# Transformer layer with causal self-attention, cross-attention and top-1 mixture of experts

A Trainium2 kernel in raw Bass, and a series of changes to it. Each change is traced through the code, then its result is given.

The kernel gives each engine its own instruction stream in one block, and semaphores order all work between them. Self-attention and cross-attention update `x_all` in SBUF; a router then picks one of 16 experts per token and gives each token a row `pos` in a list of 32 tiles of 128 rows. Gpsimd scatters the scaled rows into `xg_d`, SP loads each tile with its expert's weights, tensor, scalar and vector compute the expert, and scalar's `put_rows` stores the result into `yg_d` through two buffers counted by `yo_out[0]` and `yo_out[1]`. Gpsimd waits until both counts are 272, gathers the rows back into `xn_all`, vector adds them into `x_all`, and SP stores four blocks per `out_ready` increment.

## The inputs

The reference program's inputs, by name, type and shape:

~~~text
x: float32 [2, 1024, 256]
ctx_768: float32 [2, 154, 192]
L0_attn_Wq: float32 [256, 256]
L0_attn_bq: float32 [256]
L0_attn_Wk: float32 [256, 256]
L0_attn_bk: float32 [256]
L0_attn_Wv: float32 [256, 256]
L0_attn_bv: float32 [256]
L0_attn_Wo: float32 [256, 256]
L0_attn_bo: float32 [256]
L0_xattn_w_q: float32 [256, 1024]
L0_xattn_w_k: float32 [192, 1024]
L0_xattn_w_v: float32 [192, 1024]
L0_xattn_w_o: float32 [1024, 256]
L0_xattn_b_o: float32 [256]
L0_ffn_w_router: float32 [16, 256]
L0_ffn_gate_up_proj: float32 [16, 256, 1024]
L0_ffn_down_proj: float32 [16, 512, 256]
L0_ffn_w_gate: float32 [512, 256]
L0_ffn_w_up: float32 [512, 256]
L0_ffn_w_down: float32 [256, 512]
~~~

## The kernel

This version passes the check below. Parts that the changes do not touch are left out, as marked.

~~~python
from contextlib import ExitStack
import numpy as np
import concourse.bass as bass
from concourse import mybir
F32 = mybir.dt.float32
BF16 = mybir.dt.bfloat16
U32 = mybir.dt.uint32
I32 = mybir.dt.int32
ALU = mybir.AluOpType
ACT = mybir.ActivationFunctionType
AX = mybir.AxisListType
P = 128
B, S, C = 2, 1024, 256
CB = 4
CT = CB * P
NCH = B * S // CT
FC = C // P
NBLK = B * S // P
EPS = 1e-5
NEG = -1.0e30
H, HD = 16, 16
GH = 4
NG = B * H // GH
VW = 32
SELF_SCALE = HD ** -0.5
Q_PART = (0, 0, 0, 1, 1, 2)
K_PART = (0, 1, 2, 0, 1, 0)
NPROD = len(Q_PART)
RUNS = ((0, 3), (3, 2), (5, 1))
KROWS = NPROD * HD
KROWS_M = KROWS + 3
QB = S // P
STEPS = [(qc, kb) for qc in range(S // CT) for kb in [*range(qc * CB, (qc + 1) * CB), *range(qc * CB)]]
NST = len(STEPS)
UNITS = [(h, qb) for h in range(GH) for qb in (0,1,2,3,4,5,6,7)]
NU = len(UNITS)
UNITS_AT = {2: 4, 3: 4, 4: 4, 5: 4, 6: 4, 7: 4, 8: 4, 9: 4}
UNIT_STEPS = list(UNITS_AT)
assert sum(UNITS_AT.values()) == NU
SPLIT_STEP = UNIT_STEPS[-1] + 1
TURN_STEP = (CB + 1, 1)
TURNS = NU + 3
P_SLOTS, S_SLOTS = 8, 3
XH, XD = 16, 64
SK, CD = 154, 192
CK = CD // 2
PAIRS = XH // 2
PK = 2 * SK
KC = 103
NKC = 3
XI = XH * XD
XSCALE = XD ** -0.5
XU = PAIRS * CB
T_LAG, PV_LAG = 3, 5
E, F = 16, 512
FF = F // P
WS = 4
NT = 32
def bcast_rows(v):
    return v.rearrange("(o n) -> o n", o=1).to_broadcast((P, v.shape[0]))
def build(nc, x, ctxT, wq, bq, wk, bk, wv, bv, wo, bo, wqx, wkx, wvx, wox, box, wr, wgu, wdn, wsg, wsu, wsd, out):
    parts_d = nc.dram_tensor("qk_parts", (3, 2, B, C, S), BF16, kind="Internal").ap()
    vx_d = nc.dram_tensor("cross_values", (B, SK, XI), F32, kind="Internal").ap()
    xg_d = nc.dram_tensor("expert_rows_in", (NT * P, C), F32, kind="Internal").ap()
    yg_d = nc.dram_tensor("expert_rows_out", (NT * P, C), F32, kind="Internal").ap()
    with ExitStack() as ctx:
        def sb(name, shape, dt=F32, where=ctx):
            return where.enter_context(nc.sbuf_tensor(name, shape, dt))
        def sem(name):
            return ctx.enter_context(nc.semaphore(name))
        x_all = sb("x_all", [P, NBLK, C])
        ident = sb("ident", [P, P])
        identb = sb("identb", [P, P], BF16)
# ... lines 74 to 76 left out
        onesb = sb("onesb", [P, P], BF16)
        xn_all = sb("xn_all", [P, NBLK, C])
        stats = sb("stats", [P, CB, 6])
        mv = sb("mv", [P, CB, 2])
# ... lines 81 to 87 left out
        wr_s = sb("wr_s", [P, FC, E])
        zeros = sb("zeros", [P, C])
        with ExitStack() as attn:
            y_tok = sb("y_tok", [P, NG // 2, QB, 2 * GH * HD], F32, attn)
# ... lines 92 to 132 left out
        with ExitStack() as moe:
# ... lines 134 to 144 left out
            steps128 = sb("steps128", [P, NBLK], F32, moe)
            over = sb("over", [P, E, NBLK], F32, moe)
            tiles = sb("tiles", [P, E], F32, moe)
            ones_e = sb("ones_e", [P, E], F32, moe)
            ends = sb("ends", [P, E], F32, moe)
            base_t = sb("base", [P, E], F32, moe)
            posf = sb("posf", [P, NBLK], F32, moe)
            pos = sb("pos", [P, NBLK], U32, moe)
            tno = sb("tno", [1, NT], F32, moe)
            passed = sb("passed", [1, NT, E], F32, moe)
            eotf = sb("eotf", [1, NT], F32, moe)
            eot = sb("eot", [1, NT], I32, moe)
            act_s = [sb(f"act{s}", [P, FF, P], F32, moe) for s in range(2)]
            hT = [sb(f"hT{s}", [P, FF, P], F32, moe) for s in range(2)]
            yo = [sb(f"yo{s}", [P, C], F32, moe) for s in range(2)]
            xgT = [sb(f"xgT{s}", [P, FC, P], F32, moe) for s in range(2)]
            xg = [sb(f"xg{s}", [P, C], F32, moe) for s in range(WS)]
            wgu_s = [sb(f"wgu{s}", [P, FC, 2 * F], F32, moe) for s in range(WS)]
            wdn_s = [sb(f"wdn{s}", [P, FF, C], F32, moe) for s in range(WS)]
        ps = ctx.enter_context(nc.psum_tensor("ps", [P, 8, 512], F32))
        passed_wait = {e: sem(f"passed_{e}") for e in ("dve", "pool", "pe")}
        def wait_apart(eng, name, which, value):
            eng.wait_ge(which, value)
            eng.sem_inc(passed_wait[name], 1)
        class Use:
            def __init__(self, n, slot):
                self.n, self.slot = n, slot
        def use_before(j):
            return Use(j, j % 2)
        def units_of(k):
            first = sum(n for kk, n in UNITS_AT.items() if kk < k)
            return range(first, first + UNITS_AT[k])
        def use_of(g, s, what, u=0, last=False):
            before_out = units_of(TURN_STEP[0])[-1] + 1
            j = {"unit": u + (u >= before_out), "out0": before_out, "max": NU + 1, "out1": NU + 2}[what]
            if last:
                j = {"out0": 0, "out1": 1}[what]
            return Use(g * TURNS + (NU + 1 + j), (NU + 1 + s * TURNS + j) % 2)
        MT_ALL = NU + 1 + (NG - 1) * TURNS + 2 + 2
        class Chain:
            def __init__(self, eng, name):
                self.eng, self.sem, self.base, self.n = eng, sem(name), 0, 0
            def add(self, ins):
                ins.then_inc(self.sem, 1)
                self.n += 1
            def wait(self):
                self.eng.wait_ge(self.sem, self.base + self.n)
            def wait_apart(self, name):
                wait_apart(self.eng, name, self.sem, self.base + self.n)
            def turn(self, i, per):
                self.start, self.per = self.base + self.n, per
                self.base, self.n = i * per + self.start, 0
            def turned(self, turns):
                assert self.n == self.per, (self.n, self.per)
                self.base, self.n = self.start + turns * self.per, 0
# ... lines 200 to 202 left out
        in_cross, in_shared = sem("in_cross"), sem("in_shared")
        zero_rows = sem("zero_rows")
        kx_ready, kx_act, kx_dve = sem("kx_ready"), sem("kx_act"), sem("kx_dve")
        vc_ready, vc_act, vc_dve, vc_out = sem("vc_ready"), sem("vc_act"), sem("vc_dve"), sem("vc_out")
# ... lines 207 to 224 left out
        sx_ready, mx_ready, ex_ready, px_ready = sem("sx_ready"), sem("mx_ready"), sem("ex_ready"), sem("px_ready")
        tx_ready, tx_act, tx_dve = sem("tx_ready"), sem("tx_act"), sem("tx_dve")
        ox_ready, ox_act, ox_dve = sem("ox_ready"), sem("ox_act"), sem("ox_dve")
        wox_done, x2_ready, xn3_ready, lg_ready = sem("wox_done"), sem("x2_ready"), sem("xn3_ready"), sem("lg_ready")
        mxl_ready, exp_ready, oh_ready, rank_ready, tno_ready = sem("mxl_ready"), sem("exp_ready"), sem("oh_ready"), sem("rank_ready"), sem("tno_ready")
        xs_ready, pos_ready, eot_ready, scattered = sem("xs_ready"), sem("pos_ready"), sem("eot_ready"), sem("scattered")
        gs_ready, us_ready, gs_silu, hs_ready, us_taken, ds_ready, ds_taken = (sem(n) for n in ("gs_ready", "us_ready", "gs_silu", "hs_ready", "us_taken", "ds_ready", "ds_taken"))
        w_in = [sem(f"w_in{s}") for s in range(WS)]
        xg_in = [sem(f"xg_in{s}") for s in range(WS)]
        te_ready, xgT_ready, ge_ready, ue_ready, silu_ready, he_ready, de_ready, yo_ready = (sem(n) for n in ("te_ready", "xgT_ready", "ge_ready", "ue_ready", "silu_ready", "he_ready", "de_ready", "yo_ready"))
        yo_out = [sem(f"yo_out{s}") for s in range(2)]
        gathered = [sem(f"gathered{n}") for n in range(4)]
        out_ready, stored = sem("out_ready"), sem("stored")
        block = ctx.enter_context(nc.Block())
        @block.sync
        def _(sp):
            def rows(w):
                return w.rearrange("(t p) n -> p t n", p=P)
            def load_context_and_weights():
                sp.dma_start(ctx_s[:], ctxT.rearrange("(t p) n -> p t n", p=CK)).then_inc(in_ctx, 16)
                sp.dma_start(wkx_s[:], wkx.rearrange("(t p) n -> p t n", p=CK)).then_inc(in_ctx, 16)
                sp.dma_start(wvx_s[:], wvx.rearrange("(t p) n -> p t n", p=CK)).then_inc(in_ctx, 16)
                sp.dma_start(x_all[:], x.rearrange("b (k p) c -> p (b k) c", p=P)).then_inc(in_x, 16)
                for n, w in enumerate((wq, wk, wv)):
                    sp.dma_start(wqkv[:, :, n, :], rows(w)).then_inc(in_qkv, 16)
                for n, b_ in enumerate((bq, bk)):
                    sp.dma_start(bqk[:, 2 * n:2 * n + 2], b_.rearrange("(t p) -> p t", p=P), allow_slow_non_contiguous=True).then_inc(in_qkv, 16)
                sp.dma_start(bv_s[:], bcast_rows(bv)).then_inc(in_qkv, 16)
                sp.dma_start(bo_s[:], bcast_rows(bo)).then_inc(in_rest, 16)
                sp.dma_start(box_s[:], bcast_rows(box)).then_inc(in_rest, 16)
                sp.dma_start(wo_s[:], rows(wo)).then_inc(in_rest, 16)
                sp.dma_start(wr_s[:], rows(wr)).then_inc(in_rest, 16)
                sp.wait_ge(ready_zero, 1)
                for t in range(NT):
                    sp.dma_start(xg_d[t * P:(t + 1) * P, :], zeros[:]).then_inc(zero_rows, 16)
            def store_parts(b, cc):
                c = b * 2 + cc
                for j, (ready, done) in enumerate(((hi_ready, hi_out), (mid_ready, mid_out), (lo_ready, lo_out))):
                    for qk in range(2):
                        dst = parts_d[j, qk, bass.ds(b, 1), :, bass.ds(cc * CT, CT)].rearrange("o (m p) t -> p (o m) t", p=P)
                        if qk == 0:
                            sp.wait_ge(ready, c + 1)
                        sp.dma_start(dst, qp[:, j, 2 * qk:2 * qk + 2, :]).then_inc(done, 16)
            def load_stacks(g, s):
                for part, st, qk in ((Q_PART, qst, 0), (K_PART, kst, 1)):
                    for j, n in RUNS:
                        if qk == 0:
                            src = parts_d[part[j]:part[j] + 1, qk].to_broadcast((n, B, C, S))
                        else:
                            src = parts_d[part[j]:part[j] + n, qk]
                        src = src.rearrange("a b (g d h) t -> a (b g) d (h t)", h=GH, d=HD)[:, bass.ds(g, 1)]
                        sp.dma_start(st[s][HD * j:HD * (j + n), :, :].rearrange("p h t -> p (h t)"),
                                     src.rearrange("a o d n -> a (o d) n")).then_inc(q_in[s], 16)
            def load_shift(g, s):
                sp.wait_ge(shift_ready, g + 1)
                for j in range(3):
                    sp.dma_start(qst[s][KROWS + j:KROWS + j + 1, :, :].rearrange("o h (b q) -> o (h b) q", q=P),
                                 nmp[:, j, :]).then_inc(shift_in[s], 16)
# ... lines 283 to 325 left out
            def load_tile(t, s):
                e = sp.value_load(eot[0:1, bass.ds(t, 1)], min_val=0, max_val=E - 1)
                row = sp.snap(t)
                sp.dma_start(xg[s][:], xg_d.rearrange("(t p) c -> t p c", p=P)[bass.ds(row, 1)].rearrange("o p c -> (o p) c")).then_inc(xg_in[s], 16)
                sp.dma_start(wgu_s[s][:], wgu[bass.ds(e, 1)].rearrange("o (t p) n -> p (o t) n", p=P)).then_inc(w_in[s], 16)
                sp.dma_start(wdn_s[s][:], wdn[bass.ds(e, 1)].rearrange("o (t p) n -> p (o t) n", p=P)).then_inc(w_in[s], 16)
            for s in range(WS):
                load_tile(s, s)
            with sp.Fori(1, NT // WS) as i:
                for s in range(WS):
                    sp.wait_ge(de_ready, i * WS + (s + 1 - WS))
                    load_tile(i * WS + s, s)
            for n in range(4):
                sp.wait_ge(out_ready, n + 1)
                sp.dma_start(out.rearrange("b (k p) c -> p (b k) c", p=P)[:, 4 * n:4 * n + 4, :], x_all[:, 4 * n:4 * n + 4, :]).then_inc(stored, 16)
            sp.wait_ge(stored, 64)
        @block.gpsimd
        def _(pool):
            chain = Chain(pool, "pool_chain")
            def do(ins):
                chain.add(ins)
                chain.wait()
            def tri(t, op, fill, base=0):
                return pool.affine_select(out=t[:], in_=t[:], compare_op=op, fill=fill, base=base,
                                          pattern=[[-1, P]], channel_multiplier=1)
            def powers(ready, done, turn):
                wait_apart(pool, "pool", ready, turn + 1)
                do(pool.tensor_scalar(vpe[:], mv[:, :, 1], EPS, None, ALU.add))
                pool.tensor_tensor(rstd[:], vpe[:], mhalf[:], ALU.pow).then_inc(done, 1)
            do(pool.memset(zeros[:], 0.0))
            pool.sem_inc(ready_zero, 1)
            do(pool.memset(ident[:], 0.0))
# ... lines 358 to 364 left out
            with pool.Fori(0, NCH) as c:
                chain.turn(c, 1)
                powers(var_ready, rstd_ready, c)
            chain.turned(NCH)
            do(pool.memset(maskq[:], 0.0))
            do(tri(maskq, ALU.is_ge, NEG))
            do(pool.memset(maskk[:], NEG))
            do(tri(maskk, ALU.is_gt, 0.0))
            do(pool.memset(before[:], 0.0))
            do(tri(before, ALU.is_ge, 1.0))
# ... lines 375 to 384 left out
            for k in range(NBLK):
                ins = pool.tensor_tensor(x_all[:, k, :], x_all[:, k, :], bo_s[:], ALU.add)
                chain.add(ins)
            chain.wait()
            pool.sem_inc(bo_added, 1)
            def copy_values(g, s):
                src = v_all[:].rearrange("p b g k n -> p (b g) k n")[:, bass.ds(g, 1)].rearrange("p o k (h d) -> p (o k) h d", h=GH)
                pool.tensor_copy(vp[s][:, :, :, 0:HD], src).then_inc(vp_ready[s], 1)
# ... lines 393 to 402 left out
            for c in range(NCH):
                powers(var2_ready, rstd2_ready, c)
                pool.wait_ge(xn2_ready, c + 1)
                for k in range(c * CB, c * CB + CB):
                    chain.add(pool.tensor_tensor(x_all[:, k, :], x_all[:, k, :], box_s[:], ALU.add))
                chain.wait()
                pool.sem_inc(box_added, 1)
            with pool.Fori(0, NCH) as c:
                chain.turn(c, 1)
                powers(var2_ready, rstd2_ready, c + NCH)
            chain.turned(NCH)
            pool.wait_ge(ox_act, NCH * PAIRS // 2)
            pool.wait_ge(ox_dve, NCH * PAIRS // 2)
            do(pool.iota(em99[:], [[1, E]], base=-99, channel_multiplier=0, allow_small_or_imprecise_dtypes=True))
            do(pool.iota(steps128[:], [[P, NBLK]], base=0, channel_multiplier=0, allow_small_or_imprecise_dtypes=True))
            do(pool.iota(tno[:], [[1, NT]], base=0, channel_multiplier=0, allow_small_or_imprecise_dtypes=True))
            do(pool.memset(ones_e[:], 1.0))
            pool.sem_inc(tno_ready, 1)
            pool.wait_ge(zero_rows, 16 * NT)
            pool.wait_ge(pos_ready, 1)
            for k in range(NBLK):
                pool.wait_ge(xs_ready, k + 1)
                pool.indirect_dma_start(out=xg_d, out_offset=bass.IndirectOffsetOnAxis(ap=pos[:, k:k + 1], axis=0),
                                        in_=xn_all[:, k, :], in_offset=None).then_inc(scattered, 16)
            pool.wait_ge(scattered, 16 * NBLK)
            for s in range(2):
                pool.wait_ge(yo_out[s], 16 * (NT // 2 + 1))
            for k in range(NBLK):
                pool.indirect_dma_start(out=xn_all[:, k, :], out_offset=None, in_=yg_d,
                                        in_offset=bass.IndirectOffsetOnAxis(ap=pos[:, k:k + 1], axis=0)).then_inc(gathered[k // 4], 16)
        @block.scalar
        def _(act):
            act.sem_inc(p_ready, S_SLOTS)
            act.sem_inc(qk_taken, 1)
            act.wait_ge(ready_zero, 2)
            for m in range(PAIRS):
                act.wait_ge(kx_ready, m + 1)
                act.copy(kx[0:XD, :, m, 0:SK], ps[0:XD, m % 4, 0:B * SK].rearrange("p (b k) -> p b k", b=B)).then_inc(kx_act, 1)
            for n in range(0, 8, 2):
                act.wait_ge(vc_ready, n + 1)
                act.copy(vtmp[:, n // 4, n // 2 % 2, 0:512], ps[0:SK // 2, 4 + n % 4, :]).then_inc(vc_act, 1)
            act.wait_ge(in_qkv, 96)
            act.wait_ge(vc_out, 16)
# ... lines 446 to 457 left out
            def exps(g, k):
                qc, kb = STEPS[k]
                n = (qc + 1) * CT - max(qc * CT, kb * P)
                act.wait_ge(pv_done, g * NST + (k + 1))
                for h in range(GH):
                    v = k * GH + h
                    act.wait_ge(s_ready, g * (NST * GH) + (v + 1))
                    act.activation(probs[:, v % P_SLOTS, 0:n], ps[:, 4 + v % S_SLOTS, 0:n], ACT.Exp, scale=SELF_SCALE).then_inc(p_ready, 1)
# ... lines 466 to 468 left out
            def copy_output(g, qc):
                act.wait_ge(pv_done, g * NST + ((CB, NST)[qc] + 2))
                act.copy(osb[:, qc, :], ps[:, 7, :]).then_inc(o_copied, 1)
            def steps_from_2(g):
                for k in range(2, NST):
                    exps(g, k)
                    if k == CB:
                        copy_output(g, 0)
# ... lines 477 to 519 left out
            def copy_turned(c):
                act.wait_ge(t3_ready, c + 1)
                act.copy(xnT_all[:, :, c * CT:(c + 1) * CT], ps[:, 4 + c % 2 * 2:6 + c % 2 * 2, :]).then_inc(xnT3_ready, 1)
            def silu_shared(c):
                for m in range(FF):
                    act.wait_ge(gs_ready, c * FF + (m + 1))
                    act.wait_ge(hs_ready, c * FF + (m + 1))
                    act.activation(sgl[:], ps[:, 2, :], ACT.Silu).then_inc(gs_silu, 1)
            for c in range(NCH - 1):
                copy_turned(c)
            silu_shared(0)
            copy_turned(NCH - 1)
            silu_shared(1)
            act.wait_ge(mxl_ready, 1)
            act.activation(emx[:], mx[:], ACT.Exp, scale=-1.0).then_inc(exp_ready, 1)
            with act.Fori(2, NCH) as c:
                silu_shared(c)
            for s in range(2):
                act.sem_inc(yo_out[s], 16)
            def put_rows(t, s, i1):
                act.wait_ge(de_ready, t + 1)
                act.wait_ge(yo_out[s], i1 * 16)
                act.copy(yo[s][:], ps[:, 6 + s, 0:C]).then_inc(yo_ready, 1)
                dst = yg_d.rearrange("(t p) c -> t p c", p=P)[bass.ds(t, 1)].rearrange("o p c -> (o p) c")
                act.wait_ge(yo_ready, t + 1)
                act.dma_start(dst, yo[s][:]).then_inc(yo_out[s], 16)
            def silu(t, s):
                act.wait_ge(ge_ready, t + 1)
                act.activation(act_s[s][:], ps[:, 2 + 2 * s, :].rearrange("p (f q) -> p f q", f=FF), ACT.Silu).then_inc(silu_ready, 1)
            silu(0, 0)
            with act.Fori(0, NT // 2 - 1) as i:
                silu(i * 2 + 1, 1)
                put_rows(i * 2, 0, i + 1)
                silu(i * 2 + 2, 0)
                put_rows(i * 2 + 1, 1, i + 1)
            silu(NT - 1, 1)
            put_rows(NT - 2, 0, NT // 2)
            put_rows(NT - 1, 1, NT // 2)
        @block.tensor
        def _(pe):
            def mm(out_, lhsT, rhs, start, stop):
                return pe.matmul(out_, lhsT, rhs, start=start, stop=stop, skip_group_check=True)
# ... lines 562 to 577 left out
            def turn_rows(src, bank, done):
                for k in range(CB):
                    for f in range(FC):
                        ins = pe.transpose(ps[:, bank + f, k * P:(k + 1) * P], src(k, f), ident[:])
                ins.then_inc(done, 1)
# ... lines 583 to 588 left out
            for c in range(NCH):
                pe.wait_ge(xn_ready, c + 1)
                turn_rows(lambda k, f: xn_all[:, c * CB + k, f * P:(f + 1) * P], 0, t1_ready)
                pe.wait_ge(xnT_ready, c + 1)
                pe.wait_ge(qk_taken, c + 1)
# ... lines 594 to 613 left out
            def turn_max(use):
                pe.wait_ge(m_taken, use.n + 2)
                pe.transpose(ps[:, 2 * use.slot, 0:P], nmax[:], ident[:]).then_inc(m_ready, 1)
            def turn_output(use, g, qc):
                pe.wait_ge(o_copied, g * 2 + (qc + 2))
                pe.wait_ge(m_taken, use.n + 1)
                for k in range(CB):
                    ins = pe.transpose(ps[:, 2 * use.slot, k * P:(k + 1) * P], osb[:, qc, k * P:(k + 1) * P], ident[:])
                ins.then_inc(m_ready, 1)
# ... lines 623 to 654 left out
            def first_steps(g, s, i1):
                pe.wait_ge(vp_ready[s], i1)
                pe.wait_ge(shift_in[s], i1 * 48)
                scores(g, s, 0)
# ... lines 659 to 664 left out
                        def some(h):
                            for u in units[len(units) * h // GH:len(units) * (h + 1) // GH]:
                                max_unit(use_of(g, s, "unit", u), 1 - s, u)
# ... lines 668 to 675 left out
            def turn_group(g, s, next_i1):
                steps_from_2(g, s, next_i1)
                first_steps(g + 1, 1 - s, next_i1)
                values(g, s, NST - 1)
                scores(g + 1, 1 - s, 1)
                turn_output(use_of(g, s, "out1"), g, 1)
                values(g + 1, 1 - s, 0)
# ... lines 683 to 695 left out
            def project(c):
                pe.wait_ge(yT_ready, c + 1)
                for k in range(CB):
                    for f in range(FC):
                        ins = mm(ps[:, 2 + c % 2 * 2 + k // 2, k % 2 * C:(k % 2 + 1) * C], yT[c % 2][:, f, k * P:(k + 1) * P], wo_s[:, f, :], f == 0, f == FC - 1)
                ins.then_inc(wo_done, 1)
            def turn_normed(c):
                pe.wait_ge(xn2_ready, c + 1)
                if c >= 1:
                    pe.wait_ge(xnT2_ready, c)
                turn_rows(lambda k, f: xn_all[:, c * CB + k, f * P:(f + 1) * P], 6, t2_ready)
            for c in range(NCH):
                b, qb = c // 2, c % 2 * CB
# ... lines 709 to 763 left out
            def turn_for_moe(c):
                pe.wait_ge(xn3_ready, c + 1)
                if c >= 2:
                    pe.wait_ge(xnT3_ready, c - 1)
                turn_rows(lambda k, f: xn_all[:, c * CB + k, f * P:(f + 1) * P], 4 + c % 2 * 2, t3_ready)
            def shared_expert(c):
                for m in range(FF):
# ... lines 771 to 778 left out
                pe.wait_ge(us_taken, c * FF + (FF + 1))
                pe.wait_ge(ds_taken, c + 1)
                for k in range(CB):
                    for m in range(FF):
# ... lines 783 to 799 left out
            for k in range(NBLK - 1):
                n = NBLK - 1 - k
                mm(ps[:, 0, (k + 1) * E:NBLK * E], onesb[:], onehotb[:, k:k + 1, :].to_broadcast((P, n, E)), False, k == NBLK - 2)
            for k in range(NBLK):
                ins = mm(ps[:, 1, 0:E], onesb[:], onehotb[:, k, :], k == 0, k == NBLK - 1)
# ... lines 805 to 807 left out
            def turn_tile(t, s, i1):
                pe.wait_ge(xg_in[s], i1 * 16)
                for f in range(FC):
                    ins = pe.transpose(ps[:, s % 2, f * P:(f + 1) * P], xg[s][:, f * P:(f + 1) * P], ident[:])
                ins.then_inc(te_ready, 1)
            def gate_up(t, s, i1):
                pe.wait_ge(w_in[s], i1 * 32)
                pe.wait_ge(xgT_ready, t + 1)
                for half, done in ((0, ge_ready), (1, ue_ready)):
                    for m in range(FF):
                        for f in range(FC):
                            ins = mm(ps[:, 2 + 2 * (s % 2) + half, m * P:(m + 1) * P], wgu_s[s][:, f, half * F + m * P:half * F + (m + 1) * P],
                                     xgT[s % 2][:, f, :], f == 0, f == FC - 1)
                    ins.then_inc(done, 1)
            def down(t, s):
                pe.wait_ge(he_ready, t + 1)
                for m in range(FF):
                    ins = mm(ps[:, 6 + s % 2, 0:C], hT[s % 2][:, m, :], wdn_s[s][:, m, :], m == 0, m == FF - 1)
                ins.then_inc(de_ready, 1)
            pe.wait_ge(ds_taken, NCH + 1)
            turn_tile(0, 0, 1)
            gate_up(0, 0, 1)
            turn_tile(1, 1, 1)
            def tile(t, s, i):
                gate_up(t + 1, (s + 1) % WS, i + 1 + (s + 1) // WS)
                down(t, s)
                turn_tile(t + 2, (s + 2) % WS, i + 1 + (s + 2) // WS)
            with pe.Fori(0, NT // WS - 1) as i:
                for s in range(WS):
                    tile(i * WS + s, s, i)
            i = NT // WS - 1
            for s in range(WS - 2):
                tile(i * WS + s, s, i)
            gate_up(NT - 1, WS - 1, NT // WS)
            down(NT - 2, WS - 2)
            down(NT - 1, WS - 1)
        @block.vector
        def _(dve):
            chain = Chain(dve, "dve_chain")
            def do(ins):
                chain.add(ins)
                chain.wait()
            def norm(block_of, out_of, var, rst, done, turn):
                for k in range(CB):
                    ins = dve.bn_stats(stats[:, k, :], block_of(k))
                    chain.add(ins)
                chain.wait_apart("dve")
                for k in range(CB):
                    ins = dve.bn_aggr(mv[:, k, :], stats[:, k, :])
                ins.then_inc(var, 1)
                dve.wait_ge(rst, turn + 1)
                for k in range(CB):
                    for o in out_of(k):
                        ins = dve.tensor_scalar(o, block_of(k), mv[:, k, 0:1], rstd[:, k:k + 1], ALU.subtract, ALU.mult)
                ins.then_inc(done, 1)
            dve.sem_inc(v_taken, 1)
# ... lines 864 to 876 left out
            with dve.Fori(0, NCH) as c:
                chain.turn(c, CB)
                norm(lambda k: x_all[:, bass.ds(c * CB + k, 1), :].rearrange("p o c -> p (o c)"),
                     lambda k: [xn_all[:, bass.ds(c * CB + k, 1), :].rearrange("p o c -> p (o c)")],
                     var_ready, rstd_ready, xn_ready, c)
            chain.turned(NCH)
            dve.wait_ge(in_qkv, 96)
            with dve.Fori(0, B) as b:
                with dve.Fori(0, S // CT) as cc:
                    c = b * 2 + cc
                    dve.wait_ge(hi_ready, c + 1)
                    chain.turn(c, 1)
                    do(dve.tensor_tensor(qr[:], qf[:], qp[:, 0], ALU.subtract))
                    dve.sem_inc(qf_free, 1)
# ... lines 891 to 896 left out
                    for k in range(CB):
                        ins = dve.tensor_tensor(v_all[:, bass.ds(b, 1), :, bass.ds(cc * CB + k, 1), :].rearrange("p o g q n -> p (o g) (q n)"),
                                                ps[:, 6 + k // 2, k % 2 * C:(k % 2 + 1) * C].rearrange("p (g n) -> p g n", g=GH),
                                                bv_s[:].rearrange("p (g n) -> p g n", g=GH), ALU.add)
                    ins.then_inc(v_taken, 1)
                    dve.wait_ge(lo_ready, c + 1)
            chain.turned(NCH)
            def take_max(use, u):
                h, qb = UNITS[u]
                keys = (qb + 1) * P
                slot = 2 * use.slot
                dve.wait_ge(m_ready, use.n + 1)
                dve.tensor_reduce(nmax[:, h * QB + qb:h * QB + qb + 1], ps[:, slot:slot + 2, :].rearrange("p a n -> p (a n)")[:, 0:keys], AX.X, ALU.max,
                                  negate=True).then_inc(m_taken, 1)
            def split_max(use):
                dve.wait_ge(m_ready, use.n + 1)
                t = ps[0:NU, 2 * use.slot, 0:P]
                do(dve.tensor_copy(nmp[:, 0, :], t))
                dve.tensor_tensor(nmr[:], t, nmp[:, 0, :], ALU.subtract).then_inc(m_taken, 1)
                dve.wait_ge(m_taken, use.n + 3)
                do(dve.tensor_copy(nmp[:, 1, :], nmr[:]))
                dve.tensor_tensor(nmp[:, 2, :], nmr[:], nmp[:, 1, :], ALU.subtract).then_inc(shift_ready, 1)
            def take_output(use, i, s, qc):
                dve.wait_ge(m_ready, use.n + 1)
                o = ps[:, 2 * use.slot, :].rearrange("p (k h w) -> p k h w", k=CB, h=GH)
                do(dve.reciprocal(rsum[:, qc], o[:, :, :, HD:HD + 1]))
                dst = y_tok[:, bass.ds(i, 1), qc * CB:(qc + 1) * CB, s * GH * HD:(s + 1) * GH * HD].rearrange("p o k (h d) -> p (o k) h d", h=GH)
                dve.tensor_tensor(dst, o[:, :, :, 0:HD], rsum[:, qc].to_broadcast((P, CB, GH, HD)), ALU.mult).then_inc(m_taken, 1)
            def steps_from_2(i, s, lookahead):
                g = i * 2 + s
                for k in range(2, NST):
                    if lookahead and k in UNIT_STEPS:
                        for u in units_of(k):
                            take_max(use_of(g, s, "unit", u), u)
                    if lookahead and k == SPLIT_STEP:
                        split_max(use_of(g, s, "max"))
                    if k == TURN_STEP[0]:
                        take_output(use_of(g, s, "out0", last=not lookahead), i, s, 0)
# ... lines 935 to 937 left out
            with dve.Fori(0, NG // 2 - 1) as i:
                chain.turn(i, 8)
                for s in range(2):
                    steps_from_2(i, s, True)
                    take_output(use_of(i * 2 + s, s, "out1"), i, s, 1)
            chain.turned(NG // 2 - 1)
            i = NG // 2 - 1
            steps_from_2(i, 0, True)
# ... lines 946 to 949 left out
            for c in range(NCH):
                dve.wait_ge(wo_done, c + 1)
                xc = x_all[:, c * CB:(c + 1) * CB, :]
                do(dve.tensor_tensor(xc, xc, ps[:, 2 + c % 2 * 2:4 + c % 2 * 2, :].rearrange("p a (k c) -> p (a k) c", k=2), ALU.add))
                norm(lambda k: x_all[:, c * CB + k, :], lambda k: [xn_all[:, c * CB + k, :]], var2_ready, rstd2_ready, xn2_ready, c)
            dve.wait_ge(vx_free, 1)
            with dve.Fori(0, NCH) as c:
                chain.turn(c, CB + 1 + XU)
                def rows(k):
                    return x_all[:, bass.ds(c * CB + k, 1), :].rearrange("p o c -> p (o c)")
                xc = x_all[:, bass.ds(c * CB, CB), :]
                for u in range(XU + PV_LAG + 2):
                    w = u - T_LAG - 1
# ... lines 963 to 968 left out
                    if u < XU:
                        dve.wait_ge(sx_ready, c * XU + (u + 1))
                        dve.tensor_reduce(nmx[:, u % 4, :], ps[:, (0, 1, 4, 5)[u % 4], 0:PK].rearrange("p (h k) -> p h k", h=2), AX.X, ALU.max,
                                          negate=True).then_inc(mx_ready, 1)
                    w = u - 1
                    if 0 <= w < XU:
                        dve.wait_ge(ex_ready, c * XU + (w + 1))
                        do(dve.reciprocal(rsx[:, w % 4, :], smx[:, w % 4, :]))
                        for h in range(2):
                            pp = px[:, w % 4, SK * h:SK * h + SK]
                            ins = dve.tensor_scalar(pp, pp, rsx[:, w % 4, h:h + 1], None, ALU.mult)
                        ins.then_inc(px_ready, 1)
                    w = u - PV_LAG - 1
# ... lines 982 to 985 left out
                dve.wait_ge(box_added, c + 1)
                chain.add(dve.tensor_tensor(xc, xc, ps[:, 0:2, :].rearrange("p a (k c) -> p (a k) c", k=2), ALU.add))
                chain.wait_apart("dve")
                dve.sem_inc(x2_ready, 1)
                norm(rows, lambda k: [xn_all[:, bass.ds(c * CB + k, 1), :].rearrange("p o c -> p (o c)")],
                     var2_ready, rstd2_ready, xn3_ready, c + NCH)
            chain.turned(NCH)
            dve.sem_inc(hs_ready, 1)
            dve.sem_inc(us_taken, 1)
            dve.sem_inc(ds_taken, 1)
            dve.sem_inc(gs_silu, 1)
            def gate_shared(c):
                for m in range(FF):
                    dve.wait_ge(gs_silu, c * FF + (m + 2))
                    dve.wait_ge(us_ready, c * FF + (m + 1))
                    dve.tensor_tensor(shT[:, m, :], sgl[:], ps[:, 3, :], ALU.mult).then_inc(us_taken, 1)
                    dve.wait_ge(us_taken, c * FF + (m + 2))
                    dve.sem_inc(hs_ready, 1)
                dve.wait_ge(ds_ready, c + 1)
                xc = x_all[:, bass.ds(c * CB, CB), :]
                do(dve.tensor_tensor(xc, xc, ps[:, 4:6, :].rearrange("p a (k c) -> p (a k) c", k=2), ALU.add))
                dve.sem_inc(ds_taken, 1)
            gate_shared(0)
            dve.wait_ge(tno_ready, 1)
# ... lines 1010 to 1012 left out
            def per_block(t):
                return t[:].rearrange("p (k o) -> p k o", o=1).to_broadcast(shape)
            def per_expert(t):
                return t[:].rearrange("p (o e) -> p o e", o=1).to_broadcast(shape)
            dve.tensor_reduce(mx[:], lg_all[:], AX.X, ALU.max).then_inc(mxl_ready, 1)
            dve.wait_ge(mxl_ready, 1)
            do(dve.tensor_tensor(cand[:], lg_all[:], per_block(mx), ALU.is_ge))
            do(dve.tensor_tensor(cand[:], cand[:], per_expert(em99), ALU.mult))
            do(dve.tensor_reduce(pick[:], cand[:], AX.X, ALU.min))
            do(dve.tensor_tensor(onehot[:], per_expert(em99), per_block(pick), ALU.is_equal))
            dve.tensor_copy(onehotb[:], onehot[:]).then_inc(oh_ready, 1)
            gate_shared(1)
            dve.wait_ge(rank_ready, 1)
            do(dve.tensor_tensor(over[:], ps[:, 1, 0:E].rearrange("p (e o) -> p e o", o=1).to_broadcast((P, E, NBLK)),
                                 steps128[:].rearrange("p (o k) -> p o k", o=1).to_broadcast((P, E, NBLK)), ALU.is_gt))
            do(dve.tensor_reduce(tiles[:], over[:], AX.X, ALU.add))
            do(dve.tensor_tensor_scan(ends[:], ones_e[:], tiles[:], 0.0, ALU.mult, ALU.add))
            do(dve.tensor_tensor(passed[:], ends[0:1, :].rearrange("p (o e) -> p o e", o=1).to_broadcast((1, NT, E)),
                                 tno[:].rearrange("p (t o) -> p t o", o=1).to_broadcast((1, NT, E)), ALU.is_le))
            do(dve.tensor_reduce(eotf[:], passed[:], AX.X, ALU.add))
            do(dve.tensor_scalar(eotf[:], eotf[:], float(E - 1), None, ALU.min))
            dve.tensor_copy(eot[:], eotf[:]).then_inc(eot_ready, 1)
            do(dve.tensor_tensor(base_t[:], ends[:], tiles[:], ALU.subtract))
            do(dve.tensor_scalar(base_t[:], base_t[:], float(P), None, ALU.mult))
            do(dve.tensor_tensor(cand[:], ps[:, 0, 0:NBLK * E].rearrange("p (k e) -> p k e", e=E), per_expert(base_t), ALU.add))
            do(dve.tensor_tensor(cand[:], cand[:], onehot[:], ALU.mult))
            do(dve.tensor_reduce(posf[:], cand[:], AX.X, ALU.add))
            dve.tensor_copy(pos[:], posf[:]).then_inc(pos_ready, 1)
            dve.wait_ge(exp_ready, 1)
            do(dve.tensor_scalar(score[:], emx[:], 1.0, None, ALU.add))
            do(dve.reciprocal(score[:], score[:]))
            for k in range(NBLK):
                dve.tensor_scalar(xn_all[:, k, :], xn_all[:, k, :], score[:, k:k + 1], None, ALU.mult).then_inc(xs_ready, 1)
            with dve.Fori(0, NCH - 2) as i:
                chain.turn(i, 1)
                gate_shared(i + 2)
            chain.turned(NCH - 2)
            def take_rows(t, s):
                dve.wait_ge(te_ready, t + 1)
                dve.tensor_copy(xgT[s][:], ps[:, s, 0:C].rearrange("p (f q) -> p f q", f=FC)).then_inc(xgT_ready, 1)
            def gated(t, s):
                dve.wait_ge(silu_ready, t + 1)
                dve.wait_ge(ue_ready, t + 1)
                dve.tensor_tensor(hT[s][:], act_s[s][:], ps[:, 3 + 2 * s, :].rearrange("p (f q) -> p f q", f=FF), ALU.mult).then_inc(he_ready, 1)
            take_rows(0, 0)
            gated(0, 0)
            take_rows(1, 1)
            with dve.Fori(0, NT // 2 - 1) as i:
                gated(i * 2 + 1, 1)
                take_rows(i * 2 + 2, 0)
                gated(i * 2 + 2, 0)
                take_rows(i * 2 + 3, 1)
            gated(NT - 1, 1)
            for n in range(4):
                dve.wait_ge(gathered[n], 64)
                xc = x_all[:, 4 * n:4 * n + 4, :]
                dve.tensor_tensor(xc, xc, xn_all[:, 4 * n:4 * n + 4, :], ALU.add).then_inc(out_ready, 1)
_OUT = ("out_dram", (B, S, C))
def kernel(**inputs):
    import concourse.bacc as bacc
    from concourse.bass_utils import run_bass_kernel_spmd
    def a(name):
        return np.asarray(inputs[name])
    def by_group(w):
        return w.reshape(-1, H // GH, GH, HD).swapaxes(-1, -2).reshape(w.shape)
    arrays = {
        "x": a("x"), "ctxT": a("ctx_768").transpose(2, 0, 1).reshape(CD, B * SK),
        "wq": by_group(a("L0_attn_Wq")), "bq": by_group(a("L0_attn_bq")),
        "wk": by_group(a("L0_attn_Wk")), "bk": by_group(a("L0_attn_bk")),
        "wv": a("L0_attn_Wv"), "bv": a("L0_attn_bv"), "wo": a("L0_attn_Wo"), "bo": a("L0_attn_bo"),
        "wqx": a("L0_xattn_w_q"), "wkx": a("L0_xattn_w_k"), "wvx": a("L0_xattn_w_v"), "wox": a("L0_xattn_w_o"), "box": a("L0_xattn_b_o"),
        "wr": a("L0_ffn_w_router").T, "wgu": a("L0_ffn_gate_up_proj"), "wdn": a("L0_ffn_down_proj"),
        "wsg": a("L0_ffn_w_gate").T, "wsu": a("L0_ffn_w_up").T, "wsd": a("L0_ffn_w_down").T,
    }
    arrays = {k: np.ascontiguousarray(v) for k, v in arrays.items()}
    nc = bacc.Bacc("TRN2", target_bir_lowering=False, num_devices=1)
    aps = {k: nc.dram_tensor(k + "_dram", v.shape, mybir.dt.from_np(v.dtype), kind="ExternalInput").ap() for k, v in arrays.items()}
    out = nc.dram_tensor(_OUT[0], _OUT[1], F32, kind="ExternalOutput").ap()
    build(nc, **aps, out=out)
    r = run_bass_kernel_spmd(nc, [{k + "_dram": v for k, v in arrays.items()}], core_ids=[0])
    return np.asarray(r.results[0][_OUT[0]])
~~~

## The check

Each version is built for the chip and then run in the instruction-level simulator with its race detector on. The run must end, and the outputs must be finite and agree with the reference within bounds. A version can fail by a data race (a PSUM bank conflict among them), a semaphore race, a deadlock, NaN or inf, wrong values, a read of memory that it has not written, or a refusal by the build. The simulator fills memory that was never written with NaN and refuses most reads of bytes that still belong to an earlier tile.

## Change 1, to the kernel above

~~~diff
--- before.py
+++ after.py
@@ -154,6 +154,9 @@
             passed = sb("passed", [1, NT, E], F32, moe)
             eotf = sb("eotf", [1, NT], F32, moe)
             eot = sb("eot", [1, NT], I32, moe)
+            used = sb("used", [1, NT], F32, moe)
+            usedn = sb("usedn", [1, 2], F32, moe)
+            filled = sb("filled", [1, 2], I32, moe)
             act_s = [sb(f"act{s}", [P, FF, P], F32, moe) for s in range(2)]
             hT = [sb(f"hT{s}", [P, FF, P], F32, moe) for s in range(2)]
             yo = [sb(f"yo{s}", [P, C], F32, moe) for s in range(2)]
@@ -234,6 +237,7 @@
         te_ready, xgT_ready, ge_ready, ue_ready, silu_ready, he_ready, de_ready, yo_ready = (sem(n) for n in ("te_ready", "xgT_ready", "ge_ready", "ue_ready", "silu_ready", "he_ready", "de_ready", "yo_ready"))
         yo_out = [sem(f"yo_out{s}") for s in range(2)]
         gathered = [sem(f"gathered{n}") for n in range(4)]
+        filled_ready = sem("filled_ready")
         out_ready, stored = sem("out_ready"), sem("stored")
         block = ctx.enter_context(nc.Block())
         @block.sync
@@ -257,6 +261,8 @@
                 sp.wait_ge(ready_zero, 1)
                 for t in range(NT):
                     sp.dma_start(xg_d[t * P:(t + 1) * P, :], zeros[:]).then_inc(zero_rows, 16)
+                for t in range(E, NT):
+                    sp.dma_start(yg_d[t * P:(t + 1) * P, :], zeros[:]).then_inc(zero_rows, 16)
             def store_parts(b, cc):
                 c = b * 2 + cc
                 for j, (ready, done) in enumerate(((hi_ready, hi_out), (mid_ready, mid_out), (lo_ready, lo_out))):
@@ -418,15 +424,17 @@
             do(pool.iota(tno[:], [[1, NT]], base=0, channel_multiplier=0, allow_small_or_imprecise_dtypes=True))
             do(pool.memset(ones_e[:], 1.0))
             pool.sem_inc(tno_ready, 1)
-            pool.wait_ge(zero_rows, 16 * NT)
+            pool.wait_ge(zero_rows, 16 * (2 * NT - E))
             pool.wait_ge(pos_ready, 1)
             for k in range(NBLK):
                 pool.wait_ge(xs_ready, k + 1)
                 pool.indirect_dma_start(out=xg_d, out_offset=bass.IndirectOffsetOnAxis(ap=pos[:, k:k + 1], axis=0),
                                         in_=xn_all[:, k, :], in_offset=None).then_inc(scattered, 16)
+            pool.wait_ge(filled_ready, 1)
             pool.wait_ge(scattered, 16 * NBLK)
+            counts = [pool.value_load(filled[0:1, s:s + 1], min_val=16 * (E // 2 + 1), max_val=16 * (NT // 2 + 1)) for s in range(2)]
             for s in range(2):
-                pool.wait_ge(yo_out[s], 16 * (NT // 2 + 1))
+                wait_apart(pool, "pool", yo_out[s], counts[s])
             for k in range(NBLK):
                 pool.indirect_dma_start(out=xn_all[:, k, :], out_offset=None, in_=yg_d,
                                         in_offset=bass.IndirectOffsetOnAxis(ap=pos[:, k:k + 1], axis=0)).then_inc(gathered[k // 4], 16)
@@ -536,6 +544,7 @@
                 silu_shared(c)
             for s in range(2):
                 act.sem_inc(yo_out[s], 16)
+            act.wait_ge(zero_rows, 16 * (2 * NT - E))
             def put_rows(t, s, i1):
                 act.wait_ge(de_ready, t + 1)
                 act.wait_ge(yo_out[s], i1 * 16)
@@ -1038,6 +1047,10 @@
             do(dve.tensor_tensor(cand[:], cand[:], onehot[:], ALU.mult))
             do(dve.tensor_reduce(posf[:], cand[:], AX.X, ALU.add))
             dve.tensor_copy(pos[:], posf[:]).then_inc(pos_ready, 1)
+            do(dve.tensor_tensor(used[:], ends[0:1, E - 1:E].to_broadcast((1, NT)), tno[:], ALU.is_gt))
+            do(dve.tensor_reduce(usedn[:], used[:].rearrange("o (i s) -> o s i", s=2), AX.X, ALU.add))
+            do(dve.tensor_scalar(usedn[:], usedn[:], 16.0, 16.0, ALU.mult, ALU.add))
+            dve.tensor_copy(filled[:], usedn[:]).then_inc(filled_ready, 1)
             dve.wait_ge(exp_ready, 1)
             do(dve.tensor_scalar(score[:], emx[:], 1.0, None, ALU.add))
             do(dve.reciprocal(score[:], score[:]))
~~~

The change zeroes the `yg_d` rows of tiles `E` to `NT - 1`, makes `put_rows` follow that zeroing, and starts the gathers at `yo_out` counts computed from the tiles in use. Two things are to be checked: whether `yo_out[s]` at `counts[s]` means that every `yg_d` row named by `pos` has landed, and whether `put_rows` stores still in flight touch no row the gathers read.

`put_rows` waits `yo_out[s]` at `i1 * 16` before it refills `yo[s]`, so one store per semaphore is in flight, and `16 * (n + 1)` means that the first `n` stores of that parity have landed. `counts[s]` is 16 times the used tiles of parity `s`, plus 16. `pos` stays below 128 times `ends[E - 1]`, so every row named by it has landed.

Stores still in flight go to tiles from `ends[E - 1]` upward, which no gather reads. The 48 zero stores give 768 = `16 * (2 * NT - E)`, and scalar waits for that before its first `put_rows`.

The end of the program decides. Each `yo_out[s]` climbs to 16 + 16 * 16 = 272. 2048 tokens over 16 experts fill 16 to 31 tiles, so `counts[1]` is at most 256, and `counts[0]` is 272 only with 31 tiles. Scalar's largest wait is 256, and SP ends on `stored`. With 30 tiles or fewer neither final increment has an engine ordered after it. The values in `out` do not depend on those stores, but their increments race with the program's end.

Verdict: it fails with a semaphore race.

Result: the version failed with a semaphore race.

~~~text
SemaphoreRace: The program ends on core 0 but no engine of the core is ordered after these semaphore increments. Wait for each on core 0 before the program ends (a plain Pool drain also waits for Pool's own DMAs):
  semaphore $210 yo_out0: Activation (I-1718) (incremented it to 272)
  semaphore $211 yo_out1: Activation (I-1723) (incremented it to 272)
~~~

## Change 2, to the kernel above

~~~diff
--- before.py
+++ after.py
@@ -430,6 +430,14 @@
             for k in range(NBLK):
                 pool.indirect_dma_start(out=xn_all[:, k, :], out_offset=None, in_=yg_d,
                                         in_offset=bass.IndirectOffsetOnAxis(ap=pos[:, k:k + 1], axis=0)).then_inc(gathered[k // 4], 16)
+            pool.wait_ge(ds_taken, NCH + 1)
+            for n in range(4):
+                pool.wait_ge(gathered[n], 64)
+                for k in range(4 * n, 4 * n + 4):
+                    ins = pool.tensor_tensor(x_all[:, k, :], x_all[:, k, :], xn_all[:, k, :], ALU.add)
+                    chain.add(ins)
+                chain.wait()
+                pool.sem_inc(out_ready, 1)
         @block.scalar
         def _(act):
             act.sem_inc(p_ready, S_SLOTS)
~~~

The change adds to the gpsimd block, after the gathers, a loop that adds `xn_all` into `x_all` and increments `out_ready`. Two things are to be checked: whether each block of `xn_all` is added into `x_all` exactly once across all engines, and whether `out_ready` at `n + 1` means that the four blocks SP then stores are final and no engine is still writing them.

Vector still ends with its own loop: for each `n` it waits `gathered[n]` at 64 and adds four blocks of `xn_all` into `x_all`. The new gpsimd loop waits for the same 64 and adds the same four blocks one by one. Every block is therefore added twice.

The two additions are also unordered. `ds_taken` at `NCH + 1` = 5 puts gpsimd after the last `gate_shared`, and `yo_out` at 272 puts it after `gated(NT - 1, 1)`; neither reaches vector's final loop. `gathered[0]` is incremented by the gathers alone. Once it is 64, vector can add into blocks 0 to 3 while gpsimd may still have later gathers to issue; gpsimd then reads block 0 of `x_all` with nothing ordering it after that vector write. This is a data race.

`out_ready` is the second fault: it receives 8 increments against SP's waits of 1 to 4, so a store can leave while the other engine still writes. The racing read of `x_all` is met first, because it precedes gpsimd's first increment there.

Verdict: it fails with a data race.

Result: the version failed with a data race.

~~~text
RaceCondition: Single-core race (core 0)
READ(x_all) without proper synchronization with prior op WRITE(x_all) which is DVE instruction #1227, but this READ is only synchronized with DVE instructions through #1226.
Prior Instruction I-6274 : DVE TensorTensor wait:S[gathered0]>=64 out=[dt.float32@x_all_set:[[4096, 128], [1, 1024]]] in=[dt.float32@x_all_set:[[4096, 128], [1, 1024]], dt.float32@xn_all_set:[[4096, 128], [1, 1024]]] op=AluOpType.add  update:S[out_ready]++1
Current Instruction I-828 :  PL TensorTensor wait:S[gathered0]>=64 out=[dt.float32@x_all_set:[[4096, 128], [1, 256]]] in=[dt.float32@x_all_set:[[4096, 128], [1, 256]], dt.float32@xn_all_set:[[4096, 128], [1, 256]]] op=AluOpType.add  update:S[pool_chain]++1
~~~

## Change 3, to the kernel above

~~~diff
--- before.py
+++ after.py
@@ -154,6 +154,9 @@
             passed = sb("passed", [1, NT, E], F32, moe)
             eotf = sb("eotf", [1, NT], F32, moe)
             eot = sb("eot", [1, NT], I32, moe)
+            used = sb("used", [1, NT], F32, moe)
+            usedn = sb("usedn", [1, 2], F32, moe)
+            filled = sb("filled", [1, 2], I32, moe)
             act_s = [sb(f"act{s}", [P, FF, P], F32, moe) for s in range(2)]
             hT = [sb(f"hT{s}", [P, FF, P], F32, moe) for s in range(2)]
             yo = [sb(f"yo{s}", [P, C], F32, moe) for s in range(2)]
@@ -234,6 +237,7 @@
         te_ready, xgT_ready, ge_ready, ue_ready, silu_ready, he_ready, de_ready, yo_ready = (sem(n) for n in ("te_ready", "xgT_ready", "ge_ready", "ue_ready", "silu_ready", "he_ready", "de_ready", "yo_ready"))
         yo_out = [sem(f"yo_out{s}") for s in range(2)]
         gathered = [sem(f"gathered{n}") for n in range(4)]
+        filled_ready = sem("filled_ready")
         out_ready, stored = sem("out_ready"), sem("stored")
         block = ctx.enter_context(nc.Block())
         @block.sync
@@ -257,6 +261,8 @@
                 sp.wait_ge(ready_zero, 1)
                 for t in range(NT):
                     sp.dma_start(xg_d[t * P:(t + 1) * P, :], zeros[:]).then_inc(zero_rows, 16)
+                for t in range(E, NT):
+                    sp.dma_start(yg_d[t * P:(t + 1) * P, :], zeros[:]).then_inc(zero_rows, 16)
             def store_parts(b, cc):
                 c = b * 2 + cc
                 for j, (ready, done) in enumerate(((hi_ready, hi_out), (mid_ready, mid_out), (lo_ready, lo_out))):
@@ -339,6 +345,8 @@
                 sp.wait_ge(out_ready, n + 1)
                 sp.dma_start(out.rearrange("b (k p) c -> p (b k) c", p=P)[:, 4 * n:4 * n + 4, :], x_all[:, 4 * n:4 * n + 4, :]).then_inc(stored, 16)
             sp.wait_ge(stored, 64)
+            for s in range(2):
+                sp.wait_ge(yo_out[s], 16 * (NT // 2 + 1))
         @block.gpsimd
         def _(pool):
             chain = Chain(pool, "pool_chain")
@@ -424,12 +432,22 @@
                 pool.wait_ge(xs_ready, k + 1)
                 pool.indirect_dma_start(out=xg_d, out_offset=bass.IndirectOffsetOnAxis(ap=pos[:, k:k + 1], axis=0),
                                         in_=xn_all[:, k, :], in_offset=None).then_inc(scattered, 16)
+            pool.wait_ge(filled_ready, 1)
             pool.wait_ge(scattered, 16 * NBLK)
+            counts = [pool.value_load(filled[0:1, s:s + 1], min_val=16 * (E // 2 + 1), max_val=16 * (NT // 2 + 1)) for s in range(2)]
             for s in range(2):
-                pool.wait_ge(yo_out[s], 16 * (NT // 2 + 1))
+                wait_apart(pool, "pool", yo_out[s], counts[s])
             for k in range(NBLK):
                 pool.indirect_dma_start(out=xn_all[:, k, :], out_offset=None, in_=yg_d,
                                         in_offset=bass.IndirectOffsetOnAxis(ap=pos[:, k:k + 1], axis=0)).then_inc(gathered[k // 4], 16)
+            pool.wait_ge(ds_taken, NCH + 1)
+            for n in range(4):
+                pool.wait_ge(gathered[n], 64)
+                for k in range(4 * n, 4 * n + 4):
+                    ins = pool.tensor_tensor(x_all[:, k, :], x_all[:, k, :], xn_all[:, k, :], ALU.add)
+                    chain.add(ins)
+                chain.wait()
+                pool.sem_inc(out_ready, 1)
         @block.scalar
         def _(act):
             act.sem_inc(p_ready, S_SLOTS)
@@ -536,6 +554,7 @@
                 silu_shared(c)
             for s in range(2):
                 act.sem_inc(yo_out[s], 16)
+            act.wait_ge(zero_rows, 16 * (2 * NT - E))
             def put_rows(t, s, i1):
                 act.wait_ge(de_ready, t + 1)
                 act.wait_ge(yo_out[s], i1 * 16)
@@ -1038,6 +1057,10 @@
             do(dve.tensor_tensor(cand[:], cand[:], onehot[:], ALU.mult))
             do(dve.tensor_reduce(posf[:], cand[:], AX.X, ALU.add))
             dve.tensor_copy(pos[:], posf[:]).then_inc(pos_ready, 1)
+            do(dve.tensor_tensor(used[:], ends[0:1, E - 1:E].to_broadcast((1, NT)), tno[:], ALU.is_gt))
+            do(dve.tensor_reduce(usedn[:], used[:].rearrange("o (i s) -> o s i", s=2), AX.X, ALU.add))
+            do(dve.tensor_scalar(usedn[:], usedn[:], 16.0, 16.0, ALU.mult, ALU.add))
+            dve.tensor_copy(filled[:], usedn[:]).then_inc(filled_ready, 1)
             dve.wait_ge(exp_ready, 1)
             do(dve.tensor_scalar(score[:], emx[:], 1.0, None, ALU.add))
             do(dve.reciprocal(score[:], score[:]))
@@ -1063,10 +1086,6 @@
                 gated(i * 2 + 2, 0)
                 take_rows(i * 2 + 3, 1)
             gated(NT - 1, 1)
-            for n in range(4):
-                dve.wait_ge(gathered[n], 64)
-                xc = x_all[:, 4 * n:4 * n + 4, :]
-                dve.tensor_tensor(xc, xc, xn_all[:, 4 * n:4 * n + 4, :], ALU.add).then_inc(out_ready, 1)
 _OUT = ("out_dram", (B, S, C))
 def kernel(**inputs):
     import concourse.bacc as bacc
~~~

The change zeroes part of `yg_d`, starts the gathers at computed `yo_out` counts, moves the final additions from vector to gpsimd, and has SP wait for all `yo_out` stores. Two things are to be checked: whether gpsimd's additions into `x_all` follow the last vector write there, and whether gpsimd's wait on `zero_rows` means that every zero store into `xg_d` has landed before the scatters.

Each `gate_shared(c)` adds into `x_all` through `do`, which waits for that addition to complete, and then increments `ds_taken`. The initial increment and `NCH` = 4 calls make 5, and gpsimd waits for 5. Vector's final loop is deleted, so gpsimd's 16 additions are the only ones of the gathered rows, and `chain.wait()` precedes each `out_ready`.

SP puts 32 `xg_d` and 16 `yg_d` stores on `zero_rows`, 768 in all; 512 alone does not say which landed. `load_shift` closes this. It follows them on SP's queue, its 32-row transfers use 16 engines, and the Trainium skill (DMA: Bandwidth & Descriptors) states that an engine's increment lands after all its earlier writes. PE's `first_steps` waits for `shift_in[s]` before the scores, `pos` is computed downstream of them, and the scatters wait `pos_ready`.

`put_rows` waits for the full 768. `counts[s]` covers all used tiles, since one store per `yo_out[s]` is in flight, and later stores touch unread tiles. SP's final waits at 272 cover the last stores.

Verdict: it passes the check.

Result: the version passed the check.

## Change 4, to the kernel above

~~~diff
--- before.py
+++ after.py
@@ -154,6 +154,9 @@
             passed = sb("passed", [1, NT, E], F32, moe)
             eotf = sb("eotf", [1, NT], F32, moe)
             eot = sb("eot", [1, NT], I32, moe)
+            used = sb("used", [1, NT], F32, moe)
+            usedn = sb("usedn", [1, 2], F32, moe)
+            filled = sb("filled", [1, 2], I32, moe)
             act_s = [sb(f"act{s}", [P, FF, P], F32, moe) for s in range(2)]
             hT = [sb(f"hT{s}", [P, FF, P], F32, moe) for s in range(2)]
             yo = [sb(f"yo{s}", [P, C], F32, moe) for s in range(2)]
@@ -234,6 +237,7 @@
         te_ready, xgT_ready, ge_ready, ue_ready, silu_ready, he_ready, de_ready, yo_ready = (sem(n) for n in ("te_ready", "xgT_ready", "ge_ready", "ue_ready", "silu_ready", "he_ready", "de_ready", "yo_ready"))
         yo_out = [sem(f"yo_out{s}") for s in range(2)]
         gathered = [sem(f"gathered{n}") for n in range(4)]
+        filled_ready = sem("filled_ready")
         out_ready, stored = sem("out_ready"), sem("stored")
         block = ctx.enter_context(nc.Block())
         @block.sync
@@ -424,9 +428,11 @@
                 pool.wait_ge(xs_ready, k + 1)
                 pool.indirect_dma_start(out=xg_d, out_offset=bass.IndirectOffsetOnAxis(ap=pos[:, k:k + 1], axis=0),
                                         in_=xn_all[:, k, :], in_offset=None).then_inc(scattered, 16)
+            pool.wait_ge(filled_ready, 1)
             pool.wait_ge(scattered, 16 * NBLK)
             for s in range(2):
-                pool.wait_ge(yo_out[s], 16 * (NT // 2 + 1))
+                n = pool.value_load(filled[0:1, s:s + 1], min_val=16 * (NT // 4 + 1), max_val=16 * (NT // 2 + 1))
+                pool.wait_ge(yo_out[s], n)
             for k in range(NBLK):
                 pool.indirect_dma_start(out=xn_all[:, k, :], out_offset=None, in_=yg_d,
                                         in_offset=bass.IndirectOffsetOnAxis(ap=pos[:, k:k + 1], axis=0)).then_inc(gathered[k // 4], 16)
@@ -1038,6 +1044,10 @@
             do(dve.tensor_tensor(cand[:], cand[:], onehot[:], ALU.mult))
             do(dve.tensor_reduce(posf[:], cand[:], AX.X, ALU.add))
             dve.tensor_copy(pos[:], posf[:]).then_inc(pos_ready, 1)
+            do(dve.tensor_tensor(used[:], ends[0:1, E - 1:E].to_broadcast((1, NT)), tno[:], ALU.is_gt))
+            do(dve.tensor_reduce(usedn[:], used[:].rearrange("o (i s) -> o s i", s=2), AX.X, ALU.add))
+            do(dve.tensor_scalar(usedn[:], usedn[:], 16.0, 16.0, ALU.mult, ALU.add))
+            dve.tensor_copy(filled[:], usedn[:]).then_inc(filled_ready, 1)
             dve.wait_ge(exp_ready, 1)
             do(dve.tensor_scalar(score[:], emx[:], 1.0, None, ALU.add))
             do(dve.reciprocal(score[:], score[:]))
~~~

The change computes on vector how many tiles of each parity are used, and gpsimd waits for those `yo_out` counts, loaded from `filled`, before gathering. Two things are to be checked: whether the register-valued `pool.wait_ge` orders the gathers after the stores of all used tiles, and whether everything the gathers access in `yg_d` is already written and free of `put_rows` stores in flight.

`filled[s]` holds 16 times the used tiles of parity `s`, plus 16, and gpsimd loads it after `filled_ready`. `put_rows` waits `yo_out[s]` at `i1 * 16` before each refill of `yo[s]`, so its stores land one after another on that semaphore. Passing the wait at `n` therefore means that all used tiles of the parity have landed, and gpsimd issues the gathers after both waits.

The gathers read only rows below 128 times `ends[E - 1]`. Those tiles are written; the unused ones need no contents, and the stores still in flight write only them.

The remaining place is the last store of each parity. The initial 16 and 16 stores bring each `yo_out[s]` to 272. The sum of `tiles` is at most 31 for 2048 tokens, so `n` is at most 256 for parity 1, and it is 272 for parity 0 only at 31. Scalar waits up to 256, and SP stops at `stored`. Below 31 tiles both final increments have no engine ordered after them when the program ends, which is a semaphore race, although `out` itself is right.

Verdict: it fails with a semaphore race.

Result: the version failed with a semaphore race.

~~~text
SemaphoreRace: The program ends on core 0 but no engine of the core is ordered after these semaphore increments. Wait for each on core 0 before the program ends (a plain Pool drain also waits for Pool's own DMAs):
  semaphore $210 yo_out0: Activation (I-1699) (incremented it to 272)
  semaphore $211 yo_out1: Activation (I-1704) (incremented it to 272)
~~~

## Change 5, on top of change 3

~~~diff
--- before.py
+++ after.py
@@ -345,8 +345,6 @@
                 sp.wait_ge(out_ready, n + 1)
                 sp.dma_start(out.rearrange("b (k p) c -> p (b k) c", p=P)[:, 4 * n:4 * n + 4, :], x_all[:, 4 * n:4 * n + 4, :]).then_inc(stored, 16)
             sp.wait_ge(stored, 64)
-            for s in range(2):
-                sp.wait_ge(yo_out[s], 16 * (NT // 2 + 1))
         @block.gpsimd
         def _(pool):
             chain = Chain(pool, "pool_chain")
@@ -426,7 +424,7 @@
             do(pool.iota(tno[:], [[1, NT]], base=0, channel_multiplier=0, allow_small_or_imprecise_dtypes=True))
             do(pool.memset(ones_e[:], 1.0))
             pool.sem_inc(tno_ready, 1)
-            pool.wait_ge(zero_rows, 16 * NT)
+            pool.wait_ge(zero_rows, 16 * (2 * NT - E))
             pool.wait_ge(pos_ready, 1)
             for k in range(NBLK):
                 pool.wait_ge(xs_ready, k + 1)
@@ -1086,6 +1084,10 @@
                 gated(i * 2 + 2, 0)
                 take_rows(i * 2 + 3, 1)
             gated(NT - 1, 1)
+            for n in range(4):
+                dve.wait_ge(gathered[n], 64)
+                xc = x_all[:, 4 * n:4 * n + 4, :]
+                dve.tensor_tensor(xc, xc, xn_all[:, 4 * n:4 * n + 4, :], ALU.add).then_inc(out_ready, 1)
 _OUT = ("out_dram", (B, S, C))
 def kernel(**inputs):
     import concourse.bacc as bacc
~~~

The change removes SP's final `yo_out` waits, raises gpsimd's `zero_rows` threshold to cover the `yg_d` zero stores, and adds the final addition loop to the vector block. Two things are to be checked: whether `zero_rows` at the new threshold means that all zero stores have landed, and whether each block of `x_all` receives its `xn_all` block once, before the `out_ready` count that releases its store.

SP's 32 stores into `xg_d` and 16 into `yg_d` add 48 * 16 = 768 to `zero_rows`, and `16 * (2 * NT - E)` is 768. Gpsimd before its scatters and scalar before `put_rows` both wait for the full sum, so every zero store has landed.

Gpsimd's loop from the version it starts from still adds all 16 blocks of `xn_all` into `x_all`, and the vector loop adds them again. Gpsimd's gathers need only the used tiles, while vector must first finish `gated(NT - 1, 1)`, so gpsimd can write blocks 0 to 3 before vector arrives. Vector then waits only for `gathered[0]` at 64, which the gathers increment and which were issued before gpsimd's additions. Its read of `x_all` is not ordered after gpsimd's write: a data race.

`out_ready` also gets 8 increments against SP's waits of 1 to 4. A further fault is that nothing waits for `yo_out[1]` at 272, since `counts[1]` is at most 256; that concerns the program's end, and the racing read executes earlier.

Verdict: it fails with a data race.

Result: the version failed with a data race.

~~~text
RaceCondition: Single-core race (core 0)
READ(x_all) without proper synchronization with prior op WRITE(x_all) which is Pool instruction #131, but this READ is only synchronized with Pool instructions through #98.
Prior Instruction I-865 :  PL TensorTensor wait:S[gathered0]>=64 out=[dt.float32@x_all_set:[[4096, 128], [1, 256]]] in=[dt.float32@x_all_set:[[4096, 128], [1, 256]], dt.float32@xn_all_set:[[4096, 128], [1, 256]]] op=AluOpType.add  update:S[pool_chain]++1
Current Instruction I-6319 : DVE TensorTensor wait:S[gathered0]>=64 out=[dt.float32@x_all_set:[[4096, 128], [1, 1024]]] in=[dt.float32@x_all_set:[[4096, 128], [1, 1024]], dt.float32@xn_all_set:[[4096, 128], [1, 1024]]] op=AluOpType.add  update:S[out_ready]++1
~~~
